# A change to a kernel

A Trainium2 kernel in Tile. Each change is traced through the code before it is run; then its result is given, and at the end why.

## The inputs

From the reference program:

~~~python
kernel_name = 'mk_gnn_preln_d1_gnn_r8_0cdbfd'
_drawn_inputs = setup_inputs
def setup_inputs(seed: int=0):
    np.random.seed(seed)
    _w = jnp.asarray
    def _rec_inputs():
        import jax
        import jax.numpy as jnp
        _gk = jax.random.key(seed)
        x = -0.0008691 + 1 * jax.random.normal(jax.random.fold_in(_gk, 1), (6250, 128), jnp.float32)
        _s = jax.random.randint(jax.random.fold_in(_gk, 2), (100000,), 0, 6250, jnp.int32)
        _d = jax.random.randint(jax.random.fold_in(_gk, 3), (100000,), 0, 6250, jnp.int32)
        _loop = jnp.arange(6250, dtype=jnp.int32)
        src = jnp.concatenate([_s, _d, _loop])
        dst = jnp.concatenate([_d, _s, _loop])
        _o = jnp.argsort(dst, stable=True)
        src = src[_o]
        dst = dst[_o]
        return (x, src, dst)
    x, src, dst = _rec_inputs()
    def _L0_gnn_setup():
        import jax, jax.numpy as jnp
        import numpy as np
        N_NODES = 1250
        N_EDGES = 80000
        IN_CH = 128
        OUT_CH = 128
        key = jax.random.key(seed)
        k1, k2, k3, k4 = jax.random.split(key, 4)
        x = jax.random.normal(k1, (N_NODES, IN_CH), dtype=jnp.float32)
        edge_index = jax.random.randint(k2, (2, N_EDGES), 0, N_NODES, dtype=jnp.int64)
        bound = 1.0 / np.sqrt(2 * IN_CH)
        W = jax.random.uniform(k3, (OUT_CH, 2 * IN_CH), dtype=jnp.float32, minval=-bound, maxval=bound)
        b = jax.random.uniform(k4, (OUT_CH,), dtype=jnp.float32, minval=-bound, maxval=bound)
        return {'x': x, 'W': W, 'b': b, 'edge_index': edge_index}
    _L0_gnn_all = _L0_gnn_setup()
    _L0_gnn_in = {k: v for k, v in _L0_gnn_all.items() if k in ('W', 'b')}
    del _L0_gnn_all
    return {'x': x, 'src': src, 'dst': dst, 'L0_gnn_W': _L0_gnn_in['W'], 'L0_gnn_b': _L0_gnn_in['b']}
def setup_inputs(seed=0):
    import zlib
    import numpy as np
    out = dict(_drawn_inputs(seed))
    spreads = {}
    factors = {}
    for name, (base, spread) in spreads.items():
        noise = np.random.default_rng([zlib.crc32(name.encode()), seed]).standard_normal(out[name].shape)
        drawn = base * np.exp(spread * noise) if base else spread * noise
        out[name] = jnp.asarray(drawn.astype(out[name].dtype))
    for name, factor in factors.items():
        out[name] = (out[name] * factor).astype(out[name].dtype)
    return out
~~~

## The kernel

This version passes the check below. Parts that the changes do not touch are left out, as marked.

~~~python
import math
from contextlib import ExitStack
import concourse.bass as bass
import concourse.tile as tile
from concourse import mybir
from concourse.masks import make_identity
F32 = mybir.dt.float32
BF16 = mybir.dt.bfloat16
I32 = mybir.dt.int32
I16 = mybir.dt.int16
F16 = mybir.dt.float16
AF = mybir.ActivationFunctionType
ALU = mybir.AluOpType
PSUM = bass.MemoryType.PSUM
DRAM = bass.MemoryType.DRAM
P = 128
FMAX = float.fromhex("0x1.fffffep+127")
BMAX = float.fromhex("0x1p+125")
BIG = 1.0e38
EPS = 1e-5
MAGIC = 12582912.0
L = 125
LD = 49
WIN = 1792
REST = 512
SH = 43
U = 8
GB = 6
TL = 10
def divisor_near(n, target, most):
    return min((d for d in range(1, most + 1) if n % d == 0), key=lambda d: abs(d - target))
def gnn_kernel(tc, x, src, dst, W, b, out):
    nc = tc.nc
    N, C = x.shape
    E = src.shape[0]
    Q = N // L
    assert C == P and Q * L == N and Q <= 50 and P * LD >= N and E >= WIN
    SB = divisor_near(E, max(math.isqrt(E), 1 + E // 400), 2048)
    NB = E // SB
    assert NB <= 512
    W2 = WIN
    NBLK = W2 // P
    assert W2 % P == 0
    NS = REST
    NG = NS // U
    assert NS % U == 0
    GQ = 10
    KF = 64 + Q
    LASTD = N - (P - 1) * LD
    SPLIT = ((0, L // 16 * 16), (L // 16 * 16, L))
    V = nc.vector
    G_ = nc.gpsimd
    A_ = nc.scalar
    T_ = nc.tensor
    def at(ap, offset, pattern):
        return bass.AP(tensor=ap.tensor, offset=ap.offset + offset, ap=pattern)
    def gather(o, table, idx):
        G_.indirect_dma_start(out=o, out_offset=None, in_=table,
                              in_offset=bass.IndirectOffsetOnAxis(ap=idx, axis=0))
    with ExitStack() as ctx:
        const = ctx.enter_context(tc.tile_pool(name="const", bufs=1))
        dram = ctx.enter_context(tc.tile_pool(name="dram", bufs=1, space=DRAM))
        Bt = dram.tile([N, C], F32, name="Bt")
        Xt = dram.tile([N, C], F32, name="Xt")
        M = dram.tile([P * NS, C], F32, name="M")
        M_v = M.rearrange("(p k) c -> p k c", k=NS)
        bad = const.tile([1, 1], I32, name="bad")
        ident = const.tile([P, P], F32, name="ident")
        with ExitStack() as body:
            body.enter_context(tc.manual_schedule())
            keep = body.enter_context(tc.tile_pool(name="keep", bufs=1))
            rows = body.enter_context(tc.tile_pool(name="rows", bufs=GB))
            identb = keep.tile([P, P], BF16, name="identb")
            Bp = keep.tile([L + 1, 3, Q, C], BF16, name="Bp")
            Sel = keep.tile([KF, Q, L + 1], F16, name="Sel")
            TQ = keep.tile([P, P * NBLK], BF16, name="TQ")
            TD = keep.tile([P, P * NBLK], BF16, name="TD")
            TV = keep.tile([P, P * NBLK], BF16, name="TV")
            Vf = [keep.tile([KF, TL * LD], F16, name=f"Vf{i}") for i in range(2)]
            vbias = keep.tile([Q, 3], F32, name="vbias")
            ridx = keep.tile([P, REST], I32, name="ridx")
            sdl = keep.tile([P, NS], F32, name="sdl")
            slim = keep.tile([P, NS], F32, name="slim")
            badc = keep.tile([P, 10], F32, name="badc")
            ones = keep.tile([P, P], F32, name="ones")
            nbias = keep.tile([P, LD + 1], F32, name="nbias")
            ends = keep.tile([P, LD + 1], F32, name="ends")
            last_e = keep.tile([P, LD], I32, name="last_e")
            limp = keep.tile([P, LD], F32, name="limp")
            rowbase = keep.tile([P, 1], F32, name="rowbase")
            R48 = keep.tile([P, LD % U, C], F32, name="R48")
            Gt = [None] * NG
            state = {"gathered": 0, "ran": 0, "prev": None}
            def gather_group():
                i = state["gathered"]
                state["gathered"] = i + 1
                G = rows.tile([P, U, C], F32, name="G")
                Gt[i] = G
                for j in range(U):
                    k = i * U + j
                    gather(G[:, j], Bt[:, :], ridx[:, k:k + 1])
            def stream_step():
# ... lines 103 to 107 left out
                G = Gt[i]
# ... lines 109 to 115 left out
            def extract(d):
                g, j = divmod(d, U)
                if j == 0:
                    Rt.append(rows.tile([P, U, C], F32, name="G") if g < LD // U else R48)
                gather(Rt[g][:, j], M[:, :], last_e[:, d:d + 1])
            def limit(d):
                g, j = divmod(d, U)
                G_.tensor_scalar(Rt[g][:, j], Rt[g][:, j], limp[:, d:d + 1], None, op0=ALU.min)
# ... lines 124 to 127 left out
            def onehots(t):
                if t >= len(tiles):
                    return []
                l0, nl = tiles[t]
                m = nl * NBLK
                s = slice(l0 * NBLK, l0 * NBLK + m)
                oq = hots[t % 2].tile([P, Q, NBLK * TL], BF16, name="OHQ")
                od = hots[t % 2].tile([P, LD, NBLK * TL], BF16, name="OHD")
                oneh[t] = (oq, od)
                return [lambda a=a: V.tensor_scalar(oq[:, a, :m], TQ[:, s], float(a), None, op0=ALU.is_equal)
                        for a in range(Q)] + \
                       [lambda a=a: V.scalar_tensor_tensor(od[:, a, :m], TD[:, s], float(a + 1), TV[:, s],
                                                           op0=ALU.is_equal, op1=ALU.mult) for a in range(LD)]
            def products(t, bank):
                if t >= len(tiles):
                    return []
                l0, nl = tiles[t]
                n = cols[t]
                st = {}
                f = Vf[t % 2]
                def mat(l, b_):
                    if l == 0 and b_ == 0:
                        st["v"] = bank()[:Q, :TL * LD]
                    oq, od = oneh[t]
                    c = l * NBLK + b_
                    T_.matmul(st["v"][:, l * LD:(l + 1) * LD], oq[:, :, c], od[:, :, c],
                              start=b_ == 0, stop=b_ == NBLK - 1)
                def rows_u():
                    A_.activation(f[:Q, :n], st["v"][:, :n], AF.Identity, bias=vbias[:, 0:1])
                def rows_t():
                    A_.activation(st["v"][:, :n], st["v"][:, :n], AF.Square, bias=vbias[:, 1:2])
                    A_.activation(f[64:64 + Q, :n], st["v"][:, :n], AF.Identity, scale=0.5, bias=vbias[:, 2:3])
                return [lambda l=l, b_=b_: mat(l, b_) for l in range(nl) for b_ in range(NBLK)] + [rows_u, rows_t]
            with ExitStack() as pre:
                pool = pre.enter_context(tc.tile_pool(name="pre", bufs=1))
                cmp_ = ExitStack()
                work = cmp_.enter_context(tc.tile_pool(name="work", bufs=3, side="right"))
                ps_d = pre.enter_context(tc.tile_pool(name="ps_d", bufs=1, space=PSUM))
                ps_t = pre.enter_context(tc.tile_pool(name="ps_t", bufs=2, space=PSUM))
                ps_m = pre.enter_context(tc.tile_pool(name="ps_m", bufs=2, space=PSUM))
                dup = ps_d.tile([P, W2], F32, name="dup")
                lasts_i = pool.tile([1, NB], I32, name="lasts_i")
# ... lines 170 to 173 left out
                Xt_q = Xt.rearrange("(q l) c -> l q c", l=L)
                xg = {}
                def load_x(g, engines):
                    n = min(U, Q - g * U)
                    if g not in xg:
                        xg[g] = rows.tile([P, U, C], F32, name="G")
                    for e, (p0, p1) in zip(engines, SPLIT):
                        e.dma_start(xg[g][p0:p1, :n], x_q[p0:p1, g * U:g * U + n])
                load_x(0, (nc.sync, A_))
                w_sb = pool.tile([P, 2 * C], F32, name="w_sb")
                A_.dma_start(w_sb, W)
                load_x(1, (nc.sync, A_))
                b_sb = pool.tile([L, 1, C], F32, name="b_sb")
                A_.dma_start(b_sb[:, 0], at(b, 0, [[0, L], [1, C]]))
                load_x(2, (nc.sync, A_))
                thr = pool.tile([P, 1], F32, name="thr")
# ... lines 190 to 192 left out
                eps = pool.tile([L, 1], F32, name="eps")
# ... lines 194 to 196 left out
                Bp_last = [Bp[96:L + 1, i].rearrange("p q c -> p (q c)").bitcast(F32) for i in range(3)]
                G_.memset(Bp_last[0], float.fromhex("-0x1.fffefep+127"))
                lasts_f = pool.tile([1, NB], F32, name="lasts_f")
                V.tensor_copy(lasts_f, lasts_i)
                p = ps_m.tile([P, 512], F32, name="pm")
                T_.matmul(p[:, :NB], ones[:1, :], lasts_f, start=True, stop=True)
                junk = pool.tile([P, WIN], BF16, name="junk")
                below = pool.tile([P, 1], F32, name="below")
                below_i = pool.tile([P, 1], I32, name="below_i")
                within = pool.tile([P, 1], F32, name="within")
                begin = pool.tile([P, 1], F32, name="begin")
                begin_i = pool.tile([P, 1], I32, name="begin_i")
# ... lines 209 to 211 left out
                dwin = pool.tile([P, WIN], I32, name="dwin")
                swin = pool.tile([P, WIN], I32, name="swin")
                blk = swin[:, :SB]
                gather(blk, dst.rearrange("(b s) -> b s", s=SB), below_i[:, 0:1])
                kk = pool.tile([P, REST], F32, name="kk")
                rr = pool.tile([KF, L + 1], F32, name="rr")
                part = pool.tile([KF, 1], F32, name="part")
                on = pool.tile([KF, 2], F32, name="on")
                r64 = pool.tile([KF, L + 1], F32, name="r64")
                cm = pool.tile([KF, L + 1], F16, name="cm")
                G_.iota(rr, pattern=[[1, L + 1]], base=-63, channel_multiplier=0, allow_small_or_imprecise_dtypes=True)
                G_.iota(part, pattern=[[1, 1]], base=0, channel_multiplier=1, allow_small_or_imprecise_dtypes=True)
                stats = pool.tile([L, Q, 6], F32, name="stats")
                mv = pool.tile([L, Q, 2], F32, name="mv")
                rstd = pool.tile([L, Q], F32, name="rstd")
                nmr = pool.tile([L, Q], F32, name="nmr")
                def moments(g):
                    for q in range(g * U, min(g * U + U, Q)):
                        V.bn_stats(stats[:, q], xg[g][:L, q % U])
                    for q in range(g * U, min(g * U + U, Q)):
                        V.bn_aggr(mv[:, q], stats[:, q])
                def scales(q0, q1):
                    r = rstd[:, q0:q1]
                    A_.activation(r, mv[:, q0:q1, 1], AF.Sqrt, bias=eps)
                    V.reciprocal(r, r)
                    V.scalar_tensor_tensor(nmr[:, q0:q1], mv[:, q0:q1, 0], -1.0, r, op0=ALU.mult, op1=ALU.mult)
                w12 = pool.tile([P, C], F32, name="w12")
                V.tensor_sub(w12, w_sb[:, :C], w_sb[:, C:])
                moments(0)
                qa = pool.tile([P, W2], F32, name="qa")
# ... lines 242 to 249 left out
                for g in (3, 4, 5):
                    xg[g] = rows.tile([P, U, C], F32, name="G")
                    V.memset(xg[g][:L, 0, 0:1], 0.0)
                    load_x(g, (nc.sync, nc.sync))
                wT = pool.tile([P, 2 * C], F32, name="wT")
                p = ps_m.tile([P, 512], F32, name="pm")
                T_.transpose(p[:, :C], w_sb[:, C:], ident)
                T_.transpose(p[:, C:2 * C], w12, ident)
                moments(1)
                for i in range(2):
# ... lines 260 to 268 left out
                moments(2)
                scales(0, 3 * U)
                A_.copy(wT, p[:, :2 * C])
                for i in (1, 2):
                    G_.memset(Bp_last[i], 0.0)
                G_.iota(kk, pattern=[[1, REST]], base=1, channel_multiplier=0, allow_small_or_imprecise_dtypes=True)
                G_.iota(nbias, pattern=[[-2, LD + 1]], base=-1, channel_multiplier=0,
# ... lines 276 to 279 left out
                dlf = dwin.bitcast(F32)
                dlc = pool.tile([P, WIN], BF16, name="dlc")
                q16 = pool.tile([P, W2], BF16, name="q16")
                KA = work.tile([P, 64 + W2], I16, name="KA", bufs=1)
                KB = work.tile([P, 64 + W2], I16, name="KB", bufs=1)
                first = pool.tile([P, W2], BF16, name="first")
                val = pool.tile([P, W2], BF16, name="val")
                csum = pool.tile([P, W2], F16, name="csum")
                nres = pool.tile([P, 1], F32, name="nres")
                todo = []
                filler = todo.append
                def pop(n=1):
                    for _ in range(min(n, len(todo))):
                        todo.pop(0)()
# ... lines 294 to 302 left out
                def count(e, s):
                    for c0 in range(0, W2, 512):
                        c1 = min(c0 + 512, W2)
                        T_.matmul(dup[:, c0:c1], identb, e[:, c0:c1], start=s == 1, stop=s == SH + 1)
                def shift(s):
                    e = work.tile([P, W2], BF16, name="eq")
                    i1 = KB[:, 65 - s:65 - s + W2] if s % 2 else KA[:, 64 - s:64 - s + W2]
                    V.tensor_tensor(e, KA[:, 64:], i1, ALU.is_equal)
                    count(e, s)
                def deep():
                    s = SH + 1
                    e = work.tile([P, W2], BF16, name="eq")
                    V.memset(e[:, :s], 0.0)
                    V.tensor_tensor(e[:, s:], dlc[:, s:], dlc[:, :W2 - s], ALU.is_equal)
                    count(e, s)
# ... lines 318 to 322 left out
                def some_hots(n):
                    if not hots:
                        hots.append(hotx.enter_context(tc.tile_pool(name="hot0", bufs=1, side="right",
                                                                    reuse_waits="tile")))
                        first_hots.extend(onehots(0))
                    for f in first_hots[:n]:
                        first_hots.pop(0)()
                for n in range(0, Q, 10):
                    filler(lambda: some_hots(10))
                def turned(s, t, b0):
                    t_v = t.rearrange("p (l b) -> p b l", b=NBLK)
                    g = min(4, NBLK - b0)
                    pt = ps_t.tile([P, 4, P], BF16, name="ptb", tag="pt")
                    for j in range(g):
                        T_.transpose(pt[:, j], s[:, (b0 + j) * P:(b0 + j + 1) * P], identb)
                    A_.copy(t_v[:, b0:b0 + g], pt[:, :g])
# ... lines 339 to 362 left out
                def move(i):
                    n = W2 - (1 << i)
                    V.tensor_scalar(sh_[:, :n], pk[:, 1 << i:], 1 << (19 + i), None, op0=ALU.bitwise_and)
                    V.copy_predicated(pk[:, :n], sh_[:, :n], pk[:, 1 << i:])
                bank0 = []
                def some_products(k, n):
                    if not bank0:
                        bank0.append(ps_m.tile([P, 512], F32, name="pm"))
                        first_hots.extend(products(0, lambda: bank0[0]))
                    for f in first_hots[:n]:
                        first_hots.pop(0)()
                for i in range(11):
                    filler(lambda i=i: move(i))
                    if i >= 5:
                        filler(lambda i=i: some_products(i, 24))
                def spread():
                    V.tensor_scalar(ridx, pk[:, :REST], 8191, None, op0=ALU.bitwise_and)
                    V.tensor_scalar(nres, csum[:, W2 - 1:W2], -1.0, float(W2), op0=ALU.mult, op1=ALU.add)
                    V.tensor_scalar(sh_[:, :REST], pk[:, :REST], 13, 63, op0=ALU.logical_shift_right,
                                    op1=ALU.bitwise_and)
                    V.tensor_scalar(kk, kk, nres, 63.0, op0=ALU.is_gt, op1=ALU.mult)
                    V.tensor_tensor(sdl, sh_[:, :REST], kk, ALU.max)
                    s = slim[:, 1:NS]
                    V.tensor_tensor(s, sdl[:, 1:NS], sdl[:, :NS - 1], ALU.is_equal)
                    V.tensor_scalar(s, s, -0.5, FMAX, op0=ALU.add, op1=ALU.mult)
                filler(spread)
                ln = ExitStack()
                lw = ln.enter_context(tc.tile_pool(name="lw", bufs=3))
                chk = pool.tile([L, Q // 2], F32, name="chk")
                st = {}
                def ln_a(i):
                    q = 2 * i
                    xs = xg[q // U][:L, q % U:q % U + 2]
                    xn = lw.tile([L, 2, C], F32, name="xn")
                    pt = ps_t.tile([P, 2, P], F32, name="pt")
                    xb = lw.tile([L, 2, C], F32, name="xb")
                    st[i] = {"pt": pt, "xb": xb}
                    for j in range(2):
                        A_.activation(xn[:, j], xs[:, j], AF.Identity, scale=rstd[:, q + j:q + j + 1],
                                      bias=nmr[:, q + j:q + j + 1])
                        T_.transpose(pt[:, j, :L], xn[:, j], ident[:L, :L])
                    G_.tensor_tensor(xb, xs, b_sb.to_broadcast([L, 2, C]), ALU.add)
                def ln_b(i):
                    hT = lw.tile([P, 2, P], F32, name="hT")
                    A_.activation(hT[:, :, :L], st[i]["pt"][:, :, :L], AF.Relu)
                    pm = st[i]["pm"] = ps_m.tile([P, 2, 2 * C], F32, name="pm")
                    for j in range(2):
                        T_.matmul(pm[:L, j], hT[:, j, :L], wT, start=True, stop=True)
                def ln_c(i):
                    q = 2 * i
                    pm = st[i]["pm"]
                    if q % U == 0:
                        st["bo", q // U] = lw.tile([L, U, C], F32, name="bo", bufs=2)
                        st["ao", q // U] = lw.tile([L, U, C], F32, name="ao", bufs=2)
                    bo, ao = (st[o, q // U][:, q % U:q % U + 2] for o in ("bo", "ao"))
                    A_.copy(Bp[:L, 0, q:q + 2], pm[:L, :, :C])
                    A_.copy(bo, pm[:L, :, :C])
                    sq = lw.tile([L, 2, 2 * C], BF16, name="sq", bufs=1)
                    A_.activation(sq, pm[:L], AF.Square, scale=float.fromhex("0x1p-70"), accum_out=chk[:, i:i + 1])
                    V.tensor_tensor(ao, pm[:L, :, C:], st[i]["xb"], ALU.add)
                    r1 = st[i]["r1"] = lw.tile([L, 2, C], F32, name="r1")
                    G_.tensor_tensor(r1, bo, Bp[:L, 0, q:q + 2], ALU.subtract)
                def ln_d(i):
                    q = 2 * i
                    r1 = st[i]["r1"]
                    A_.copy(Bp[:L, 1, q:q + 2], r1)
                    G_.tensor_tensor(Bp[:L, 2, q:q + 2], r1, Bp[:L, 1, q:q + 2], ALU.subtract)
                    if (q + 2) % U == 0 or q + 2 == Q:
                        q0 = q // U * U
                        for o, t in ((Bt_q, st["bo", q // U]), (Xt_q, st["ao", q // U])):
                            for p0, p1 in SPLIT:
                                nc.sync.dma_start(o[p0:p1, q0:q + 2], t[p0:p1, :q + 2 - q0])
                def sel(q0, step):
                    s = Sel[:, q0:q0 + GQ]
                    if step == 0:
                        G_.iota(s, pattern=[[0, GQ], [2, L + 1]], base=-127, channel_multiplier=0,
                                allow_small_or_imprecise_dtypes=True)
                    elif step < 3:
                        op, fill = ((ALU.is_equal, 0.0), (ALU.not_equal, -2.0))[step - 1]
                        G_.affine_select(out=s, in_=s, compare_op=op, fill=fill, base=q0 + (0, 64)[step - 1],
                                         pattern=[[1, GQ], [0, L + 1]], channel_multiplier=-1)
                    else:
                        G_.tensor_tensor(s, s, cm.rearrange("p (o m) -> p o m", o=1).to_broadcast([KF, GQ, L + 1]),
                                         ALU.add)
                sels = [(q0, step) for q0 in range(0, Q, GQ) for step in range(4)]
                for v in Vf:
                    G_.memset(v, 1.0)
                early = [(s, t, b0) for b0 in range(0, NBLK, 4) for s, t in ((q16, TQ), (dlc, TD))]
                NH = Q // 2
                for i in range(NH + 3):
                    if i == 2:
                        for g in (3, 4, 5):
                            moments(g)
                        load_x(6, (nc.sync, nc.sync))
                    if i == 6:
                        moments(6)
                        scales(3 * U, Q)
                    for f, k in ((ln_a, i), (ln_b, i - 1), (ln_c, i - 2)):
                        if 0 <= k < NH:
                            f(k)
                    if i >= 3:
                        ln_d(i - 3)
                    pop(6 if i < 9 else 3)
                    if i >= 2 and early:
                        turned(*early.pop(0))
                    for a in sels[:1]:
                        sel(*sels.pop(0))
                pop(len(todo))
                ln.close()
# ... lines 472 to 474 left out
                p = ps_m.tile([P, 512], F32, name="pm")
                T_.matmul(p[:1, :P], begin, ident, start=True, stop=True)
                bs = pool.tile([1, 2 * P - 1], F32, name="bs")
# ... lines 478 to 484 left out
                o = badc[:L, 5:6]
                V.tensor_scalar(junk[:L, :NH], chk, float.fromhex("0x1p110"), None, op0=ALU.is_le, op1=ALU.add,
                                accum_out=o)
                V.tensor_scalar(o, o, -1.0, float(NH), op0=ALU.mult, op1=ALU.add)
            with ExitStack() as main:
                accp = main.enter_context(tc.tile_pool(name="accp", bufs=1, reuse_waits="tile"))
                acc = accp.tile([P, P * LD], F32, name="acc")
                hots.append(hotx.enter_context(tc.tile_pool(name="hot1", bufs=1, side="right", reuse_waits="tile")))
                mid = ExitStack()
                ohp = mid.enter_context(tc.tile_pool(name="ohp", bufs=3, reuse_waits="tile"))
                two = mid.enter_context(tc.tile_pool(name="two", bufs=2, reuse_waits="tile"))
                ps_z = mid.enter_context(tc.tile_pool(name="ps_z", bufs=3, space=PSUM, reuse_waits="tile"))
                ps_s = mid.enter_context(tc.tile_pool(name="ps_s", bufs=2, space=PSUM, reuse_waits="tile"))
                ps_v = mid.enter_context(tc.tile_pool(name="ps_v", bufs=1, space=PSUM, reuse_waits="tile"))
                pairs = [(t, i) for t in range(len(tiles)) for i in range(0, Q, 2)]
                NP_ = Q // 2
                def z_and_onehot(t, i):
                    n = cols[t]
                    oh = ohp.tile([L + 1, 2, 512], BF16, name="oh")
                    for j in range(2):
                        z = ps_z.tile([L + 1, 512], F32, name="z")
                        T_.matmul(z[:, :n], Sel[:, i + j], Vf[t % 2][:, :n], start=True, stop=True)
                        A_.activation(oh[:, j, :n], z[:, :n], AF.Relu)
                    return oh
                def some(fs, left):
                    for f in fs[:-(-len(fs) // max(left, 1))]:
                        fs.pop(0)()
                def sign(c):
                    dump = two.tile([P, NS], BF16, name="dump", bufs=1)
                    A_.activation(dump, sdl, AF.Sign, scale=2.0, bias=nbias[:, c:c + 1], accum_out=ends[:, c:c + 1])
# ... lines 515 to 519 left out
                for k, (t, i) in enumerate(pairs):
                    n = cols[t]
                    left = NP_ - i // 2
                    if i == 0:
                        acc2 = two.tile([P, 2, 512], F32, name="acc2")
                        if t == len(tiles) - 1:
                            hotx.close()
                            fin = main.enter_context(tc.tile_pool(name="fin", bufs=3, side="right",
                                                                  reuse_waits="tile"))
                            xa = fin.tile([P, LD, C], F32, name="xa", bufs=1)
                            G_.memset(xa[96:, LASTD:], 0.0)
                            for p0, p1, g in ((0, P - 16, LD), (P - 16, P - 1, LD), (P - 1, P, LASTD)):
                                nc.sync.dma_start(xa[p0:p1, :g], at(Xt, p0 * LD * C, [[LD * C, p1 - p0], [1, g * C]]))
                        mats = products(t + 1, lambda: ps_v.tile([P, 512], F32, name="pv"))
# ... lines 534 to 540 left out
                    ps = ps_s.tile([P, 2, 512], F32, name="ps")
# ... lines 542 to 560 left out
                    some(soon, 10 - i // 2)
# ... lines 562 to 577 left out
                ps_f = main.enter_context(tc.tile_pool(name="ps_f", bufs=4, space=PSUM, reuse_waits="tile"))
                p = ps_f.tile([P, 4, P], F32, name="pf")
                T_.matmul(p[:1, 0, :10], ones[:, :1], badc, start=True, stop=True)
                acc_v = acc.rearrange("c (p d) -> c d p", d=LD)
                for d0 in range(0, LD, U):
                    g = min(U, LD - d0)
                    o = fin.tile([P, U, C], F32, name="o")
                    for j0 in range(0, g, 4):
                        j1 = min(j0 + 4, g)
                        pf = ps_f.tile([P, 4, P], F32, name="pf")
# ... lines 588 to 590 left out
                    if d0 == 0:
                        bsum = fin.tile([1, 1], F32, name="bsum", bufs=1)
                        V.tensor_reduce(bsum, p[:1, 0, :10], axis=mybir.AxisListType.X, op=ALU.add)
# ... lines 594 to 602 left out
        EB = divisor_near(E, P, P)
        beyond = nc.values_load(bad[0:1, 0:1], min_val=0, max_val=1 << 24)
        with tc.If(beyond > 0):
            with tc.tile_pool(name="any", bufs=1) as pool, tc.tile_pool(name="any2", bufs=2) as work, \
                    tc.tile_pool(name="ps_a", bufs=2, space=PSUM) as ps_a:
                BT = pool.tile([P, N], F32, name="BT")
                best = pool.tile([P, N], F32, name="best")
                V.memset(best, -FMAX)
                for n in range(Q):
                    t = work.tile([L, C], F32, name="t")
                    nc.sync.dma_start(t, Bt[n * L:(n + 1) * L, :])
                    p = ps_a.tile([P, P], F32, name="pa")
                    T_.transpose(p[:, :L], t, ident[:L, :L])
                    V.tensor_copy(BT[:, n * L:(n + 1) * L], p[:, :L])
                sd = pool.tile([1, 2, EB], I32, name="sd")
# ... lines 618 to 625 left out
                for n in range(Q):
                    R = work.tile([L, C], F32, name="R")
                    a = work.tile([L, C], F32, name="a")
                    xo = work.tile([L, C], F32, name="xo")
                    none = work.tile([L, C], F32, name="none")
                    mask = work.tile([L, C], I32, name="mask")
                    nc.sync.dma_start(a, Xt[n * L:(n + 1) * L, :])
                    nc.sync.dma_start(xo, x[n * L:(n + 1) * L, :])
                    p = ps_a.tile([P, P], F32, name="pa")
# ... lines 635 to 638 left out
                    V.copy_predicated(xo, mask, R)
                    nc.sync.dma_start(out[n * L:(n + 1) * L, :], xo)
_INS = ["x", "src", "dst", "L0_gnn_W", "L0_gnn_b"]
def kernel(**inputs):
# ... lines 643 to 647 left out
    for name in _INS:
        a = np.ascontiguousarray(inputs[name])
        arrays[f"in_{name}"] = a
        args.append(nc.dram_tensor(f"in_{name}", a.shape, mybir.dt.from_np(a.dtype), kind="ExternalInput").ap())
    args.append(nc.dram_tensor("out_x", inputs["x"].shape, F32, kind="ExternalOutput").ap())
# ... lines 653 to 657 left out
~~~

## The check

Each version is built for the chip and then run in the instruction-level simulator with its race detector on. The run must end, and the outputs must be finite and agree with the reference within bounds. A version can fail by a data race, a semaphore race, a deadlock, NaN or inf, wrong values, a read of memory that it has not written, or a refusal by the build. The simulator fills memory that was never written with NaN and refuses most reads of bytes that still belong to an earlier tile. Tile gives a tile its slot at its first write; tiles of one tag take their slots in the order in which the code first writes them, while other ready work may be reordered; a deadlock over slots is found when the kernel is built.

## Change 1, to the kernel above

~~~diff
--- before.py
+++ after.py
@@ -61,7 +61,8 @@
         const = ctx.enter_context(tc.tile_pool(name="const", bufs=1))
         dram = ctx.enter_context(tc.tile_pool(name="dram", bufs=1, space=DRAM))
         Bt = dram.tile([N, C], F32, name="Bt")
-        Xt = dram.tile([N, C], F32, name="Xt")
+        At = dram.tile([N, C], F32, name="At")
+        SelD = dram.tile([KF, Q, L + 1], F16, name="SelD")
         M = dram.tile([P * NS, C], F32, name="M")
         M_v = M.rearrange("(p k) c -> p k c", k=NS)
         bad = const.tile([1, 1], I32, name="bad")
@@ -81,7 +82,7 @@
             ridx = keep.tile([P, REST], I32, name="ridx")
             sdl = keep.tile([P, NS], F32, name="sdl")
             slim = keep.tile([P, NS], F32, name="slim")
-            badc = keep.tile([P, 10], F32, name="badc")
+            badc = keep.tile([P, 16], F32, name="badc")
             ones = keep.tile([P, P], F32, name="ones")
             nbias = keep.tile([P, LD + 1], F32, name="nbias")
             ends = keep.tile([P, LD + 1], F32, name="ends")
@@ -171,7 +172,7 @@
                     A_.dma_start(lasts_i, at(dst, SB - 1, [[E, 1], [SB, NB]]))
                 x_q = x.rearrange("(q l) c -> l q c", l=L)
                 Bt_q = Bt.rearrange("(q l) c -> l q c", l=L)
-                Xt_q = Xt.rearrange("(q l) c -> l q c", l=L)
+                At_q = At.rearrange("(q l) c -> l q c", l=L)
                 xg = {}
                 def load_x(g, engines):
                     n = min(U, Q - g * U)
@@ -183,8 +184,8 @@
                 w_sb = pool.tile([P, 2 * C], F32, name="w_sb")
                 A_.dma_start(w_sb, W)
                 load_x(1, (nc.sync, A_))
-                b_sb = pool.tile([L, 1, C], F32, name="b_sb")
-                A_.dma_start(b_sb[:, 0], at(b, 0, [[0, L], [1, C]]))
+                b_sb = pool.tile([1, C], F32, name="b_sb")
+                A_.dma_start(b_sb, at(b, 0, [[C, 1], [1, C]]))
                 load_x(2, (nc.sync, A_))
                 thr = pool.tile([P, 1], F32, name="thr")
                 G_.iota(thr, pattern=[[1, 1]], base=0, channel_multiplier=LD, allow_small_or_imprecise_dtypes=True)
@@ -194,6 +195,10 @@
                 G_.memset(eps, EPS)
                 V.memset(badc, 0.0)
                 V.tensor_copy(identb, ident)
+                negid = pool.tile([P, P], BF16, name="negid")
+                V.tensor_scalar_mul(negid, ident, -1.0)
+                onesb = pool.tile([3, P], BF16, name="onesb")
+                V.memset(onesb, 1.0)
                 Bp_last = [Bp[96:L + 1, i].rearrange("p q c -> p (q c)").bitcast(F32) for i in range(3)]
                 G_.memset(Bp_last[0], float.fromhex("-0x1.fffefep+127"))
                 lasts_f = pool.tile([1, NB], F32, name="lasts_f")
@@ -220,6 +225,10 @@
                 r64 = pool.tile([KF, L + 1], F32, name="r64")
                 cm = pool.tile([KF, L + 1], F16, name="cm")
                 G_.iota(rr, pattern=[[1, L + 1]], base=-63, channel_multiplier=0, allow_small_or_imprecise_dtypes=True)
+                dg = pool.tile([Q, 2, L + 1], F16, name="dg")
+                G_.iota(dg[:, 0], pattern=[[2, L + 1]], base=-127, channel_multiplier=0,
+                        allow_small_or_imprecise_dtypes=True)
+                G_.memset(dg[:, 1], -2.0)
                 G_.iota(part, pattern=[[1, 1]], base=0, channel_multiplier=1, allow_small_or_imprecise_dtypes=True)
                 stats = pool.tile([L, Q, 6], F32, name="stats")
                 mv = pool.tile([L, Q, 2], F32, name="mv")
@@ -230,14 +239,25 @@
                         V.bn_stats(stats[:, q], xg[g][:L, q % U])
                     for q in range(g * U, min(g * U + U, Q)):
                         V.bn_aggr(mv[:, q], stats[:, q])
-                def scales(q0, q1):
-                    r = rstd[:, q0:q1]
-                    A_.activation(r, mv[:, q0:q1, 1], AF.Sqrt, bias=eps)
+                def group(g):
+                    return slice(g * U, min(g * U + U, Q))
+                def scales_a(g):
+                    A_.activation(rstd[:, group(g)], mv[:, group(g), 1], AF.Sqrt, bias=eps)
+                def scales_b(g):
+                    r = rstd[:, group(g)]
                     V.reciprocal(r, r)
-                    V.scalar_tensor_tensor(nmr[:, q0:q1], mv[:, q0:q1, 0], -1.0, r, op0=ALU.mult, op1=ALU.mult)
+                    V.scalar_tensor_tensor(nmr[:, group(g)], mv[:, group(g), 0], -1.0, r, op0=ALU.mult, op1=ALU.mult)
                 w12 = pool.tile([P, C], F32, name="w12")
                 V.tensor_sub(w12, w_sb[:, :C], w_sb[:, C:])
+                bb = pool.tile([1, 3, C], BF16, name="bb")
+                bl = pool.tile([1, C], F32, name="bl")
+                b3 = pool.tile([3, 2, C], BF16, name="b3")
+                V.tensor_copy(bb[:, 0], b_sb)
+                V.tensor_sub(bl, b_sb, bb[:, 0])
+                V.tensor_copy(bb[:, 1], bl)
+                V.tensor_sub(bb[:, 2], bl, bb[:, 1])
                 moments(0)
+                scales_a(0)
                 qa = pool.tile([P, W2], F32, name="qa")
                 blk_f = qa[:, :SB]
                 V.tensor_copy(blk_f, blk)
@@ -251,11 +271,16 @@
                     xg[g] = rows.tile([P, U, C], F32, name="G")
                     V.memset(xg[g][:L, 0, 0:1], 0.0)
                     load_x(g, (nc.sync, nc.sync))
+                for k in range(3):
+                    for j in range(2):
+                        nc.sync.dma_start(b3[k:k + 1, j], bb[:, k])
                 wT = pool.tile([P, 2 * C], F32, name="wT")
                 p = ps_m.tile([P, 512], F32, name="pm")
                 T_.transpose(p[:, :C], w_sb[:, C:], ident)
                 T_.transpose(p[:, C:2 * C], w12, ident)
+                scales_b(0)
                 moments(1)
+                scales_a(1)
                 for i in range(2):
                     V.tensor_scalar(on[:, i:i + 1], part, float(Q + i), None, op0=ALU.is_equal)
                 V.tensor_tensor(rr, rr, rr, ALU.mult)
@@ -266,9 +291,8 @@
                 V.tensor_scalar(rr, rr, -1.0, 1.0, op0=ALU.mult, op1=ALU.add)
                 V.tensor_scalar(rr, rr, on[:, 1:2], None, op0=ALU.mult)
                 V.scalar_tensor_tensor(cm, r64, on[:, 0:1], rr, op0=ALU.mult, op1=ALU.add)
-                moments(2)
-                scales(0, 3 * U)
                 A_.copy(wT, p[:, :2 * C])
+                G_.memset(Sel.rearrange("p q m -> p (q m)").bitcast(F32), 0.0)
                 for i in (1, 2):
                     G_.memset(Bp_last[i], 0.0)
                 G_.iota(kk, pattern=[[1, REST]], base=1, channel_multiplier=0, allow_small_or_imprecise_dtypes=True)
@@ -277,6 +301,13 @@
                 G_.iota(rowbase, pattern=[[1, 1]], base=0, channel_multiplier=NS, allow_small_or_imprecise_dtypes=True)
                 for i, v in enumerate((62.0, 61.5, -0.125)):
                     G_.memset(vbias[:, i:i + 1], v)
+                nc.sync.dma_start(SelD, Sel)
+                for i, k in enumerate((0, 64)):
+                    nc.sync.dma_start(at(SelD, k * Q * (L + 1), [[(Q + 1) * (L + 1), Q], [1, L + 1]]), dg[:, i])
+                for q in range(2):
+                    nc.sync.dma_start(SelD[Q + q:Q + q + 1], cm[Q + q:Q + q + 1].rearrange("p (o m) -> p o m", o=1)
+                                      .to_broadcast([1, Q, L + 1]))
+                nc.sync.dma_start(Sel, SelD)
                 dlf = dwin.bitcast(F32)
                 dlc = pool.tile([P, WIN], BF16, name="dlc")
                 q16 = pool.tile([P, W2], BF16, name="q16")
@@ -388,85 +419,83 @@
                 filler(spread)
                 ln = ExitStack()
                 lw = ln.enter_context(tc.tile_pool(name="lw", bufs=3))
-                chk = pool.tile([L, Q // 2], F32, name="chk")
                 st = {}
-                def ln_a(i):
+                def norm(i, j):
+                    q = 2 * i + j
+                    if j == 0:
+                        st["xn", i] = lw.tile([L, 2, C], F32, name="xn")
+                        st["pt", i] = ps_t.tile([P, 2, P], F32, name="pt")
+                    A_.activation(st["xn", i][:, j], xg[q // U][:L, q % U], AF.Identity, scale=rstd[:, q:q + 1],
+                                  bias=nmr[:, q:q + 1])
+                def turn(i):
+                    for j in range(2):
+                        T_.transpose(st["pt", i][:, j, :L], st["xn", i][:, j], ident[:L, :L])
+                def relu(i):
+                    st["hT", i] = lw.tile([P, 2, P], F32, name="hT")
+                    A_.activation(st["hT", i][:, :, :L], st["pt", i][:, :, :L], AF.Relu)
+                def weigh(i, j):
+                    if j == 0:
+                        st["pm", i] = ps_m.tile([P, 2, 2 * C], F32, name="pm")
+                    pm = st["pm", i]
+                    T_.matmul(pm[:L, j], st["hT", i][:, j, :L], wT, start=j == 0, stop=False, skip_group_check=True)
+                    if j == 1:
+                        T_.matmul(pm[:L, :, C:], onesb[:, :L], b3, start=False, stop=False, skip_group_check=True)
+                def keep_all(i):
                     q = 2 * i
-                    xs = xg[q // U][:L, q % U:q % U + 2]
-                    xn = lw.tile([L, 2, C], F32, name="xn")
-                    pt = ps_t.tile([P, 2, P], F32, name="pt")
-                    xb = lw.tile([L, 2, C], F32, name="xb")
-                    st[i] = {"pt": pt, "xb": xb}
-                    for j in range(2):
-                        A_.activation(xn[:, j], xs[:, j], AF.Identity, scale=rstd[:, q + j:q + j + 1],
-                                      bias=nmr[:, q + j:q + j + 1])
-                        T_.transpose(pt[:, j, :L], xn[:, j], ident[:L, :L])
-                    G_.tensor_tensor(xb, xs, b_sb.to_broadcast([L, 2, C]), ALU.add)
-                def ln_b(i):
-                    hT = lw.tile([P, 2, P], F32, name="hT")
-                    A_.activation(hT[:, :, :L], st[i]["pt"][:, :, :L], AF.Relu)
-                    pm = st[i]["pm"] = ps_m.tile([P, 2, 2 * C], F32, name="pm")
-                    for j in range(2):
-                        T_.matmul(pm[:L, j], hT[:, j, :L], wT, start=True, stop=True)
-                def ln_c(i):
+                    if q % U == 0:
+                        st["ba", q // U] = lw.tile([L, U, 2 * C], F32, name="ba", bufs=2)
+                    A_.copy(st["ba", q // U][:, q % U:q % U + 2], st["pm", i][:L])
+                def piece(i, e):
+                    A_.copy(Bp[:L, e, 2 * i:2 * i + 2], st["pm", i][:L, :, :C])
+                def less(i, e):
+                    T_.matmul(st["pm", i][:L, :, :C], negid[:L, :L], Bp[:L, e, 2 * i:2 * i + 2], start=False,
+                              stop=e == 1, skip_group_check=True)
+                def store(i):
                     q = 2 * i
-                    pm = st[i]["pm"]
-                    if q % U == 0:
-                        st["bo", q // U] = lw.tile([L, U, C], F32, name="bo", bufs=2)
-                        st["ao", q // U] = lw.tile([L, U, C], F32, name="ao", bufs=2)
-                    bo, ao = (st[o, q // U][:, q % U:q % U + 2] for o in ("bo", "ao"))
-                    A_.copy(Bp[:L, 0, q:q + 2], pm[:L, :, :C])
-                    A_.copy(bo, pm[:L, :, :C])
-                    sq = lw.tile([L, 2, 2 * C], BF16, name="sq", bufs=1)
-                    A_.activation(sq, pm[:L], AF.Square, scale=float.fromhex("0x1p-70"), accum_out=chk[:, i:i + 1])
-                    V.tensor_tensor(ao, pm[:L, :, C:], st[i]["xb"], ALU.add)
-                    r1 = st[i]["r1"] = lw.tile([L, 2, C], F32, name="r1")
-                    G_.tensor_tensor(r1, bo, Bp[:L, 0, q:q + 2], ALU.subtract)
-                def ln_d(i):
-                    q = 2 * i
-                    r1 = st[i]["r1"]
-                    A_.copy(Bp[:L, 1, q:q + 2], r1)
-                    G_.tensor_tensor(Bp[:L, 2, q:q + 2], r1, Bp[:L, 1, q:q + 2], ALU.subtract)
                     if (q + 2) % U == 0 or q + 2 == Q:
                         q0 = q // U * U
-                        for o, t in ((Bt_q, st["bo", q // U]), (Xt_q, st["ao", q // U])):
+                        for o, c in ((Bt_q, 0), (At_q, C)):
                             for p0, p1 in SPLIT:
-                                nc.sync.dma_start(o[p0:p1, q0:q + 2], t[p0:p1, :q + 2 - q0])
-                def sel(q0, step):
-                    s = Sel[:, q0:q0 + GQ]
-                    if step == 0:
-                        G_.iota(s, pattern=[[0, GQ], [2, L + 1]], base=-127, channel_multiplier=0,
-                                allow_small_or_imprecise_dtypes=True)
-                    elif step < 3:
-                        op, fill = ((ALU.is_equal, 0.0), (ALU.not_equal, -2.0))[step - 1]
-                        G_.affine_select(out=s, in_=s, compare_op=op, fill=fill, base=q0 + (0, 64)[step - 1],
-                                         pattern=[[1, GQ], [0, L + 1]], channel_multiplier=-1)
-                    else:
-                        G_.tensor_tensor(s, s, cm.rearrange("p (o m) -> p o m", o=1).to_broadcast([KF, GQ, L + 1]),
-                                         ALU.add)
-                sels = [(q0, step) for q0 in range(0, Q, GQ) for step in range(4)]
-                for v in Vf:
-                    G_.memset(v, 1.0)
+                                nc.sync.dma_start(o[p0:p1, q0:q + 2], st["ba", q // U][p0:p1, :q + 2 - q0, c:c + C])
                 early = [(s, t, b0) for b0 in range(0, NBLK, 4) for s, t in ((q16, TQ), (dlc, TD))]
                 NH = Q // 2
-                for i in range(NH + 3):
-                    if i == 2:
-                        for g in (3, 4, 5):
-                            moments(g)
-                        load_x(6, (nc.sync, nc.sync))
-                    if i == 6:
-                        moments(6)
-                        scales(3 * U, Q)
-                    for f, k in ((ln_a, i), (ln_b, i - 1), (ln_c, i - 2)):
-                        if 0 <= k < NH:
-                            f(k)
-                    if i >= 3:
-                        ln_d(i - 3)
-                    pop(6 if i < 9 else 3)
-                    if i >= 2 and early:
+                for i in range(NH + 2):
+                    new, mid_, old = i < NH, 0 <= i - 1 < NH, i - 2 >= 0
+                    g = i // 4 + 2
+                    if i % 4 == 1 and 2 <= g and g * U < Q:
+                        scales_b(g)
+                    if i % 4 == 0 and g * U < Q:
+                        if g == 6:
+                            load_x(6, (nc.sync, nc.sync))
+                        moments(g)
+                    if i == 0:
+                        scales_b(1)
+                    if old:
+                        piece(i - 2, 0)
+                        keep_all(i - 2)
+                        less(i - 2, 0)
+                    if mid_:
+                        relu(i - 1)
+                        weigh(i - 1, 0)
+                    if new:
+                        norm(i, 0)
+                    if old:
+                        piece(i - 2, 1)
+                        less(i - 2, 1)
+                    if new:
+                        norm(i, 1)
+                    if mid_:
+                        weigh(i - 1, 1)
+                    if old:
+                        piece(i - 2, 2)
+                        store(i - 2)
+                    if i % 4 == 0 and g * U < Q:
+                        scales_a(g)
+                    pop(8 if i < 7 else 4)
+                    if new:
+                        turn(i)
+                    if i >= 4 and early:
                         turned(*early.pop(0))
-                    for a in sels[:1]:
-                        sel(*sels.pop(0))
                 pop(len(todo))
                 ln.close()
                 while state["gathered"] < 2:
@@ -482,10 +511,13 @@
                 V.tensor_scalar(badc[:1, 4:5], bs[:, P - 1:P], float(E - WIN), None, op0=ALU.is_lt)
                 V.tensor_scalar(badc[:1, 6:7], bs[:, 0:1], 0.0, None, op0=ALU.is_gt)
                 V.tensor_scalar(badc[:1, 8:9], lasts_f[:, NB - 1:NB], float(N - 1), None, op0=ALU.is_lt)
-                o = badc[:L, 5:6]
-                V.tensor_scalar(junk[:L, :NH], chk, float.fromhex("0x1p110"), None, op0=ALU.is_le, op1=ALU.add,
-                                accum_out=o)
-                V.tensor_scalar(o, o, -1.0, float(NH), op0=ALU.mult, op1=ALU.add)
+                for c, t, n, v in ((5, nmr, Q, float.fromhex("0x1p10")), (7, w_sb, 2 * C, float.fromhex("0x1p90")), (9, b_sb, C, float.fromhex("0x1p90"))):
+                    o = badc[:t.shape[0], c:c + 1]
+                    o2 = badc[:t.shape[0], c + 6:c + 7]
+                    V.tensor_scalar(junk[:t.shape[0], :n], t, v, None, op0=ALU.is_le, op1=ALU.add, accum_out=o)
+                    V.tensor_scalar(junk[:t.shape[0], :n], t, -v, None, op0=ALU.is_ge, op1=ALU.add, accum_out=o2)
+                    for a in (o, o2):
+                        V.tensor_scalar(a, a, -1.0, float(n), op0=ALU.mult, op1=ALU.add)
             with ExitStack() as main:
                 accp = main.enter_context(tc.tile_pool(name="accp", bufs=1, reuse_waits="tile"))
                 acc = accp.tile([P, P * LD], F32, name="acc")
@@ -528,8 +560,12 @@
                                                                   reuse_waits="tile"))
                             xa = fin.tile([P, LD, C], F32, name="xa", bufs=1)
                             G_.memset(xa[96:, LASTD:], 0.0)
-                            for p0, p1, g in ((0, P - 16, LD), (P - 16, P - 1, LD), (P - 1, P, LASTD)):
-                                nc.sync.dma_start(xa[p0:p1, :g], at(Xt, p0 * LD * C, [[LD * C, p1 - p0], [1, g * C]]))
+                            xo = fin.tile([P, LD, C], F32, name="xo", bufs=1)
+                            G_.memset(xo[96:, LASTD:], 0.0)
+                            for s, o in ((At, xa), (x, xo)):
+                                for p0, p1, g in ((0, P - 16, LD), (P - 16, P - 1, LD), (P - 1, P, LASTD)):
+                                    nc.sync.dma_start(o[p0:p1, :g],
+                                                      at(s, p0 * LD * C, [[LD * C, p1 - p0], [1, g * C]]))
                         mats = products(t + 1, lambda: ps_v.tile([P, 512], F32, name="pv"))
                         if t:
                             hot_fs = onehots(t + 2)
@@ -558,6 +594,10 @@
                         while limited < (taken - U if taken < LD else LD):
                             limit(limited)
                             limited += 1
+                    if xa is not None and i >= 24 and (i - 24) // 2 * 4 < LD:
+                        d = (i - 24) // 2 * 4
+                        ds_ = slice(d, min(d + 4, LD))
+                        G_.tensor_tensor(xa[:, ds_], xa[:, ds_], xo[:, ds_], ALU.add)
                     some(soon, 10 - i // 2)
                     some(hot_fs, left)
                     oh = nxt
@@ -577,7 +617,7 @@
                 mid.close()
                 ps_f = main.enter_context(tc.tile_pool(name="ps_f", bufs=4, space=PSUM, reuse_waits="tile"))
                 p = ps_f.tile([P, 4, P], F32, name="pf")
-                T_.matmul(p[:1, 0, :10], ones[:, :1], badc, start=True, stop=True)
+                T_.matmul(p[:1, 0, :16], ones[:, :1], badc, start=True, stop=True)
                 acc_v = acc.rearrange("c (p d) -> c d p", d=LD)
                 for d0 in range(0, LD, U):
                     g = min(U, LD - d0)
@@ -590,7 +630,7 @@
                         V.tensor_tensor(o[:, j0:j1], Rt[d0 // U][:, j0:j1], pf[:, :j1 - j0], ALU.max)
                     if d0 == 0:
                         bsum = fin.tile([1, 1], F32, name="bsum", bufs=1)
-                        V.tensor_reduce(bsum, p[:1, 0, :10], axis=mybir.AxisListType.X, op=ALU.add)
+                        V.tensor_reduce(bsum, p[:1, 0, :16], axis=mybir.AxisListType.X, op=ALU.add)
                         V.tensor_copy(bad, bsum)
                     V.tensor_add(o[:, :g], o[:, :g], xa[:, d0:d0 + g])
                     if d0 + g <= LASTD:
@@ -629,13 +669,14 @@
                     xo = work.tile([L, C], F32, name="xo")
                     none = work.tile([L, C], F32, name="none")
                     mask = work.tile([L, C], I32, name="mask")
-                    nc.sync.dma_start(a, Xt[n * L:(n + 1) * L, :])
+                    nc.sync.dma_start(a, At[n * L:(n + 1) * L, :])
                     nc.sync.dma_start(xo, x[n * L:(n + 1) * L, :])
                     p = ps_a.tile([P, P], F32, name="pa")
                     T_.transpose(p[:L], best[:, n * L:(n + 1) * L], ident)
                     V.tensor_scalar(none, p[:L], -FMAX, None, op0=ALU.is_le)
                     V.tensor_add(R, p[:L], a)
                     V.scalar_tensor_tensor(mask, R, 0.0, none, op0=ALU.mult, op1=ALU.is_equal)
+                    V.tensor_add(R, R, xo)
                     V.copy_predicated(xo, mask, R)
                     nc.sync.dma_start(out[n * L:(n + 1) * L, :], xo)
 _INS = ["x", "src", "dst", "L0_gnn_W", "L0_gnn_b"]
~~~

### Trace

1. The diff, hunk by hunk.
 - DRAM `Xt` becomes `At`; `SelD` is added as [114, 50, 126] F16. `badc` goes from 10 to 16 columns.
 - `b_sb` becomes [1, C]. New tiles are `negid` [128,128], `onesb` [3,128], `dg` [50,2,126], `bb`, `bl` and `b3` [3,2,128].
 - `scales` splits into `scales_a` and `scales_b`, run per group.
 - `Sel` is zeroed, sent to `SelD`, patched there from `dg` and `cm`, and loaded back.
 - `ln_a..ln_d`, `chk`, `sel`, `sels` and `for v in Vf: G_.memset(v, 1.0)` are removed. `norm`, `turn`, `relu`, `weigh`, `keep_all`, `piece`, `less` and `store` replace the LN part, and the pop counts change.
 - The badness tests now use columns 5, 7, 9, 11, 13 and 15.
 - `fin` gains `xo` (25088 bytes) and a chunked add of `xo` into `xa`. The final matmul and reduce take 16 columns. The fallback reads `At` and adds `xo`.

2. Do `SelD` and its round trip rebuild the old `Sel`? Sizes: 50*126 = 6300 F16 = 3150 F32 words, so the bitcast memset is whole. For k=0, row q lands at q*6300+q*126 = q*6426, which is `(Q+1)*(L+1)` = 51*126 = 6426. For k=64 the base is 64*6300, so row 64+q, column q gets -2. Rows 50 and 51 get `cm` for every q. The old code made 2m-127 on the diagonal, -2 on the second diagonal, and added `cm`, which is nonzero only where `on` is nonzero: partitions 50 and 51. The contents agree. All the DMAs are F16 to F16 on sync, so there is no cast. They overlap in one DRAM tensor, and the language orders overlapping accesses. `dg` is fully written by its iota and memset.

3. Are the bias pieces right? `bb` holds three bf16 parts of `b_sb`, and `b3[k, j]` gets part k for j=0 and 1. `onesb[:, :L]` is [3,125] and `b3` is [3,256]; the output `pm[:L, :, C:]` is [125,2,128]. K=3 matches on both sides, and 256 fp32 columns stay in one 2 KiB bank. Each operand is bf16.

4. Does the accumulation keep its sums? `weigh(i,0)` has `start=True` and writes columns 0..255; this clears the bits of the whole bank. `weigh(i,1)` has `start=False` and finds columns 256..511 clear, so it overwrites there, as the Trainium skill's PSUM page states for a matmul without first_mm. The bias then adds on set bits. `less` adds `-I @ Bp[e]` to the first half of each j; the bits are set there, so pm minus the first piece remains, and `piece(i,1)` reads that. `keep_all` comes between `piece(i,0)` and `less(i,0)`, so it stores the full value. ACT reads and PE writes of this bank alternate with tracked dependences.

5. Do the PSUM slots suffice? `ps_m` has two bufs of tag `pm`. At `weigh(i-1,0)`, `pm(i-2)` is still live, because `less(i-2,1)` follows on PE. At i=2 the slots hold pm(0) and pm(1); at i=3 pm(2) takes the slot of pm(0), freed by `piece(0,2)`. `bank0` takes a third tile of the same tag when its first product runs. If that falls inside the loop, the next `weigh` needs the slot of `pm(i-2)`, while PE still has `less(i-2,1)` behind it: a cycle. The old `ln_c` had no PE instruction there. When `bank0` starts depends on the length of `todo`. The loop now pops 7*8+20*4 = 136, and 128 of these come before the last `weigh` at i=25. The fillers in the left-out lines decide that length. This remains a possible deadlock, not a shown one.

6. Are the scales ready? Group 0: moments, `scales_a(0)`, `scales_b(0)` before the loop. Group 1: `scales_b(1)` at i=0. Group 2 has moments at i=0 and `scales_b(2)` at i=1; its first use is q=16, at i=8. Group 6: load, moments and `scales_a` at i=16, `scales_b` at i=17, and q=48 at i=24. Each precedes its use.

7. The badness tests: for `nmr`, 50 values pass `is_le` and 50 pass `is_ge`, and both sums become 50-50 = 0. `w_sb` gives 256-256 and `b_sb` 128-128. Columns 11, 13 and 15 lie within 16, and unwritten rows are zero from `V.memset(badc, 0.0)`.

8. The tail: `xa` and `xo` are loaded over the same shapes. At i=24 d=0, i=26 d=4, and so on to i=48, d=48, with a slice of one row; all 49 rows are added. Pairs step by 2, so no chunk is added twice. The main-phase tiles that are visible come to about 200 KB with `fin`'s `o`, under the about 208 KiB usable.

9. Removed writes: who supplies what `G_.memset(v, 1.0)` supplied? `Vf[i]` is [KF, 490] with KF = 114. The remaining writers are `rows_u`, which writes `f[:Q, :n]`, partitions 0..49, and `rows_t`, which writes `f[64:64 + Q, :n]`, partitions 64..113. Partitions 50..63 have no printed writer in the new version. No added hunk names `Vf`; the new memsets cover `dg`, `onesb`, `Sel` and `xo` only.

10. Are partitions 50..63 read? `z_and_onehot(0, 0)` issues `T_.matmul(z[:, :n], Sel[:, i + j], Vf[t % 2][:, :n], ...)`. The moving operand is all 114 partitions, first from `Vf[0]`. Rows 50 and 51 of `Sel` carry `cm` and need a factor of exactly 1. Rows 52..63 of `Sel` are zero, but zero times NaN is still NaN. For t=1 `Vf[1]` has the same hole, and the last t is no different. The `keep` tiles are never reused from an earlier tile, so these bytes are simply unwritten.

11. Weighing. Step 9 with step 10 is certain on every schedule: the first `z` matmul reads fourteen partitions of `Vf[0]` that nothing has written. The slot cycle of step 5 would come earlier, at the build, but rests on an unseen filler count. The forecast is a failure by a read of unwritten memory, with a slot deadlock as the main alternative.

Verdict before the run: it reads memory that it has not written, or goes out of bounds (chance of passing: 4 in 100).

### Result

The version deadlocked.

~~~text
DeadlockException: Deadlock detected!
Tile pm_1163 (needed by I-1164, InstMatmult from kernel.py::440) is waiting for a slot of tag 'pm' (without tag= or offset=, a tile's tag is its name) of pool 'ps_m' (bufs=2); all of that tag's slots are held by pm_1107, pm_1124.
If the tiles on a line above must be live at the same time, raise bufs= for their tag or give some of them another tag.
  line 694, in kernel: with tile.TileContext(nc) as tc:
~~~

## Trying a fix

Step 5 found this cycle: pm_1163 is the tile of `weigh(i - 1, 0)`, whose matmul waits for a slot held by `pm(i - 2)`, while `less(i - 2, 1)` stands behind it on the tensor engine. Counting names makes pm_1107 `pm(14)` and pm_1124 `bank0`. Steps 9 and 10 need mending too.

~~~diff
--- before.py
+++ after.py
@@ -458,4 +458,6 @@
                             for p0, p1 in SPLIT:
                                 nc.sync.dma_start(o[p0:p1, q0:q + 2], st["ba", q // U][p0:p1, :q + 2 - q0, c:c + C])
+                for v in Vf:
+                    G_.memset(v, 1.0)
                 early = [(s, t, b0) for b0 in range(0, NBLK, 4) for s, t in ((q16, TQ), (dlc, TD))]
                 NH = Q // 2
@@ -477,5 +479,4 @@
                     if mid_:
                         relu(i - 1)
-                        weigh(i - 1, 0)
                     if new:
                         norm(i, 0)
@@ -485,9 +486,10 @@
                     if new:
                         norm(i, 1)
-                    if mid_:
-                        weigh(i - 1, 1)
                     if old:
                         piece(i - 2, 2)
                         store(i - 2)
+                    if mid_:
+                        weigh(i - 1, 0)
+                        weigh(i - 1, 1)
                     if i % 4 == 0 and g * U < Q:
                         scales_a(g)
~~~

Both `weigh` calls now follow the last use of `pm(i - 2)`, so one slot carries the layer while `bank0` holds the other. The memset supplies partitions 50 to 63 of `Vf`. No tile is added. The remaining risk is order: `turned` now starts at i=4 and pops are faster, so a filler in left-out code could read `TQ` or `TD` before it is complete. Passing is somewhat more likely than not. Chance of passing: 62 in 100.

The patched version read memory that it had not written, or went out of bounds.

~~~text
RuntimeError: Attempt to read data for sbuf tensor TQ_77 (id: 11) accessed memory that's partially uninitialized
~~~

### A second try, on top of the first

The first cause was right and its deadlock is gone: the build finishes, and a second fault that it hid now shows. TQ_77 is `TQ`, 14 blocks wide; its last blocks come from the seventh entry of `early`. Before the change, entries began at i=2, so that entry came at i=8, after 9*6 = 54 pops. The change starts them at i=4 and pops 8, then 4: the entry comes at i=10, after 7*8 + 4*4 = 72. The fillers `some_hots` read `TQ` at every block, so likely one was popped between. A repair has to put the transposes before those fillers without overtaking whatever fills `q16` and `dlc`. Restoring both the start and the early pop rate does this; moving the transposes alone might read their sources too soon.

~~~diff
--- before.py
+++ after.py
@@ -494,8 +494,8 @@
                     if i % 4 == 0 and g * U < Q:
                         scales_a(g)
-                    pop(8 if i < 7 else 4)
+                    pop(6 if i < 9 else 4)
                     if new:
                         turn(i)
-                    if i >= 4 and early:
+                    if i >= 2 and early:
                         turned(*early.pop(0))
                 pop(len(todo))
~~~

Through i=8 the pops and the transposes stand in the order of the passing kernel, so `TQ` is complete after 54 pops. Only the last transpose, for `TD`, comes after 58 pops in place of 57; its readers follow the five fillers for `TQ`. The loop now pops 9*6 + 18*4 = 126. The remaining risk is a value or bank-order fault in the new accumulation; passing looks likely. Chance of passing: 77 in 100.

The patched version passed the check.

The run confirms that both orders hold in the check; the patched version was not run on a chip. The patch cures the deadlock and the `TQ` read. It gives up the overlap of `weigh(i - 1, 0)` with the steps for `i - 2`, and the change's early pop rate and late start of `turned`. That "pm_1107 `pm(14)` and pm_1124 `bank0`", and where the fillers for `TD` stand, were guesses resting on left-out fillers. That a `some_hots` filler was the reader of the incomplete `TQ` is also inferred, since the fillers before it are left out. No run separated the restored start of `turned` from the restored pop rate, and none tested the `Vf` memset alone.

## Why change 1 failed

The cycle needs two facts. A tile takes its slot at its first write, as "The check" says, and TensorE's instructions keep the order in which the kernel wrote them, because `body.enter_context(tc.manual_schedule())` fixes it. In the passing kernel `ln_c` read `pm` only on ScalarE and VectorE, so the release of `pm(i - 2)` waited for no TensorE instruction behind the first matmul of `pm(i - 1)`, even with `bank0` in the other slot.

The read of `TQ` has its own rule: a filler's place in the program is its pop, and Tile orders accesses as they are written, so a transpose written after its reader supplies nothing. The old start of `turned` and the old pop rate together kept that order.

On a chip. The build stops while the instructions are being ordered, so no program exists and nothing reaches a chip.

The trace in hindsight. Step 5 found the cycle but left it "a possible deadlock, not a shown one", because the length of `todo` was not printed. Its own count of 128 pops before the last `weigh` was enough for a strong estimate. The printed fillers number 23 (5 `some_hots`, 11 `move`, 6 `some_products`, 1 `spread`). One more per comparison up to `SH + 1` would make 67. Other left-out fillers may come on top, but about sixty more would be needed to reach 128, so `bank0` very likely starts inside the loop.

Step 11 then ranked the `Vf` read above it. A slot deadlock is found while building, before any simulated read, so a likely one should have led.

Step 1 noted that "the pop counts change", but no step followed this to the transposes of `early`, which the change also starts two iterations later. The second run showed that fault.

Steps 9 and 10 name a further fault: partitions 50 to 63 of both `Vf` tiles lose their writer. It was not run alone; the patched version restores `G_.memset(v, 1.0)`. The other counts, 136 pops and 6426 elements, are right.

To carry over. When a change adds TensorE instructions that keep a PSUM tile live past the next tile's first matmul, count every holder of that tag, including one taken by an interleaved filler. With `bufs=2`, one long-lived extra tile closes the cycle. When a change alters how fast a queue of fillers is popped, recount which writes outside the queue each filler now precedes.
